# A change to a kernel

A Trainium2 kernel in raw Bass for eight cores. Each change is traced through the code before it is run; then its result is given, and at the end why.

## The inputs

From the reference program:

~~~python
kernel_name = 'mk_adaln_d1_jaxref_r8_9c6698'
~~~

The reference program's inputs, by name, type and shape, before any split over the cores:

~~~text
L0_attn_x: float32 [8, 1024, 128]
L0_attn_W_qk: float32 [128, 1024]
L0_attn_b_qk: float32 [1024]
L0_attn_W_v: float32 [128, 512]
L0_attn_b_v: float32 [512]
L0_attn_W_out: float32 [512, 128]
L0_attn_b_out: float32 [128]
L0_attn_ln_gamma: float32 [128]
L0_attn_ln_beta: float32 [128]
L0_ffn_W_lin: float32 [128, 128]
L0_ffn_b_lin: float32 [128]
L0_ffn_gate_w: float32 [8, 128]
L0_ffn_left: float32 [8, 128, 4]
L0_ffn_right: float32 [8, 4, 128]
L0_c: float32 [8, 128]
L0_wmod: float32 [128, 768]
~~~

## The kernel

This version passes the check below. Parts that the changes do not touch are left out, as marked.

~~~python
from contextlib import ExitStack
import concourse.bass as bass
from concourse import mybir
ALU = mybir.AluOpType
ACT = mybir.ActivationFunctionType
AX = mybir.AxisListType.X
F32 = mybir.dt.float32
F32R = mybir.dt.float32r
U32 = mybir.dt.uint32
I32 = mybir.dt.int32
P = 128
BANK = 512
N_CORES = 8
LN_EPS = 1e-5
RSQRT2 = 2 ** -0.5
GATE_FLOOR = 0.25
RSQRT_BITS = float(0x5F3759DF)
RSQRT_UNIT = 0.7235409043083311
RSQRT_FACTORS = [(-0.6537130386005559, 0.8935266390693527), (-3.069275774888926, 2.7565011067560543)]
STAGES = 8
def wait(eng, sem, value):
    if value > 0:
        eng.wait_ge(sem, value)
class Steps:
    def __init__(self, eng, sem):
        self.eng, self.sem, self.n = eng, sem, 0
    def did(self, instruction):
        self.n += 1
        return instruction.then_inc(self.sem, 1)
    def settle(self, n=None):
        self.eng.wait_ge(self.sem, self.n if n is None else n)
def build_adaln(nc, x, w_qk, b_qk, w_v, b_v, w_out, vectors, w_fused, right, c_col, wmod, out):
    S, D = x.shape
    H, DH = 8, w_v.shape[1] // 8
    E, R, _ = right.shape
    PAIRS = H // 2
    HALVES = S // BANK
    JT = S // P
    IT = BANK // P
    ER = E * R
    MODS = wmod.shape[1] // D
    SCALE = DH ** -0.5
    FW = D + E + ER
    SA, CA, GA, SB, CB, GB = range(MODS)
    UNITS = [(0, 0), (0, 1)] + [(p, 0) for p in range(1, PAIRS)] + [(p, 1) for p in range(1, PAIRS)]
    NU = len(UNITS)
    LAST = NU - 1
    STEPS = NU * JT
    GROUPS = STEPS // 2
    FINISHED = [max(n for n, (_, half) in enumerate(UNITS) if half == q) for q in range(HALVES)]
    FIRST = [min(n for n, (_, half) in enumerate(UNITS) if half == q) for q in range(HALVES)]
    LEAD = JT + 3
    RING = 8
    POOL_LAST = JT - 3
# ... lines 55 to 62 stand in the diff
            return ctx.enter_context(nc.sbuf_tensor(name, shape, dt))
        def sem(name):
            return ctx.enter_context(nc.semaphore(name))
        psum = ctx.enter_context(nc.psum_tensor("psum", [P, 8, BANK], F32))
        ps_rows, ps_rows2 = psum[:, 0:2, :], psum[:, 4:6, :]
        ps_o, ps_misc = psum[:, 6, :], psum[:, 7, :]
# ... lines 69 to 79 stand in the diff
            return psum[:, (2 if j < IT else 6) + j % 2, :]
        def qk_bank(p, k):
            return psum[:, 4 + k, :] if p == 0 else psum[:, 6 + k, :] if (p, k) in LATER[:EARLY] else ps_misc
        def rows_banks(r):
            return ps_rows2 if r < LEAD and r % 2 == 1 else ps_rows
# ... lines 85 to 90 stand in the diff
            return slice(q * IT, (q + 1) * IT)
        x_sb = sb("x_sb", [P, JT, D])
        xn = sb("xn", [P, JT, D])
        h_hi, h_lo = sb("h_hi", [P, S], F32R), sb("h_lo", [P, S], F32R)
# ... lines 95 to 116 left out
        ident = sb("ident", [P, P])
# ... lines 118 to 125 left out
        N_COLS = 5
        cols = sb("cols", [P, N_COLS])
        bc = sb("bc", [P, N_COLS, D])
        wf, wfb = sb("wf", [P, FW]), sb("wfb", [P, FW])
        right_bd, rightb = sb("right_bd", [P, IT, D]), sb("rightb", [P, IT, D])
        iota_u = sb("iota_u", [P, IT, E], U32)
        res = sb("res", [P, JT, D])
# ... lines 133 to 139 stand in the diff
            def __init__(self, name, tiles):
                self.st = sb(f"{name}_st", [P, tiles, 6])
                self.mv = sb(f"{name}_mv", [P, tiles, 2])
                self.ve, self.rt, self.rs = (sb(f"{name}_{n}", [P, tiles]) for n in ("ve", "rt", "rs"))
                self.tiles, self.last = tiles, 0
        norm_x = Norm("norm_x", JT)
        norm_y = [Norm(f"norm_y{q}", IT) for q in range(HALVES)]
        norm_2 = [Norm(f"norm_2{q}", IT) for q in range(HALVES)]
# ... lines 148 to 163 left out
        ff = [FeedForward(q) for q in range(HALVES)]
        def over_tiles(ap, n=IT):
            return ap.unsqueeze(1).broadcast_to([P, n, ap.shape[-1]])
# ... lines 167 to 172 left out
        ident_made, minus_made, rows_zeroed, right_zeroed, pool_own, bc_used = (
            sem(n) for n in ("ident_made", "minus_made", "rows_zeroed", "right_zeroed", "pool_own", "bc_used"))
        w_hi_made, w_lo_made, v_mm, v_made = (sem(n) for n in ("w_hi_made", "w_lo_made", "v_mm", "v_made"))
        silu_exp, silu_made, mod_mm, mod_made, cols_made, bc_turned, bc_made, res_made = (sem(n) for n in (
            "silu_exp", "silu_made", "mod_mm", "mod_made", "cols_made", "bc_turned", "bc_made", "res_made"))
        xn1st_made, xn2nd_made, x_scaled, x_turned, h_made, h_hi_made, ybias_mm, ybias_made = (
            sem(n) for n in ("xn1st_made", "xn2nd_made", "x_scaled", "x_turned", "h_made", "h_hi_made", "ybias_mm", "ybias_made"))
        h_lo_made = [sem(f"h_lo_made{q}") for q in range(HALVES)]
        first_hi_made = [sem(f"first_hi_made{k}") for k in range(4)]
        full_made, first_lo_made, qk_mm, hi_made, lo_made = (sem(n) for n in ("full_made", "first_lo_made", "qk_mm", "hi_made", "lo_made"))
        first_m_made = [sem(f"first_m_made{i}") for i in range(2)]
        m_landed = [sem(f"m_landed{i}") for i in range(2)]
        rows_mm, rows_max, mx_made, max_turned, mT_made = (sem(n) for n in (
            "rows_mm", "rows_max", "mx_made", "max_turned", "mT_made"))
        cols_mm, exp_done, weighed, summed, late_summed = (sem(n) for n in (
            "cols_mm", "exp_done", "weighed", "summed", "late_summed"))
        den_mm, den_copied, rden_made, o_copied, o_made, out_mm, y_added, dve_own = (sem(n) for n in (
            "den_mm", "den_copied", "rden_made", "o_copied", "o_made", "out_mm", "y_added", "dve_own"))
        y_rest_made, shift_mm, y_turned, x2_made, x2b_made, xn2_made, h2_turned, h2_made, fused_mm, fused_read = (sem(n) for n in (
            "y_rest_made", "shift_mm", "y_turned", "x2_made", "x2b_made", "xn2_made", "h2_turned", "h2_made", "fused_mm", "fused_read"))
        logits_made, router_exp_made, tw_made, tw_turned, twT_made, lora_mm, part_made, out_made, stored = (sem(n) for n in (
            "logits_made", "router_exp_made", "tw_made", "tw_turned", "twT_made", "lora_mm", "part_made", "out_made", "stored"))
        x_tiles = x.rearrange("(p t) d -> p t d", p=P)
        out_tiles = out.rearrange("(p t) d -> p t d", p=P)
        W_PARTS = [slice(0, 2 * P), slice(H * P, W), slice(2 * P, H * P)]
        def head_rows(head):
            return slice(head * DH, (head + 1) * DH)
        def bias(p, k):
            return (bias_k, bias_q)[k % 2][:, p:p + 1]
# ... lines 202 to 205 left out
        def weights(w, p, k):
            at = (2 * p + k % 2) * P
            return w[:, at:at + P]
        def stage_pairs(engine, at, landed):
            to, of = (w[:, at].rearrange("p (g n) -> p g n", n=2 * P) for w in (w_stage, w_qk))
            for here, there, n in ((0, DH, P), (P, 0, DH), (P + DH, 3 * DH, DH)):
                engine.dma_start(to[:, :, here:here + n], of[:, :, there:there + n]).then_inc(landed, 16)
# ... lines 213 to 223 left out
        def _(sp):
            sp.dma_start(x_sb[:, tiles_at(0), :], x_tiles[:, tiles_at(0), :]).then_inc(x_landed[0], 16)
            sp.dma_start(x_sb[:, tiles_at(1), :], x_tiles[:, tiles_at(1), :]).then_inc(x_landed[1], 16)
            sp.dma_start(wmod_sb[:], wmod).then_inc(wmod_landed, 16)
            sp.dma_start(w_stage[:, W_PARTS[1]], w_v).then_inc(wv_landed, 16)
            sp.dma_start(wo_sb[:], w_out.rearrange("(g p) n -> p g n", p=P)).then_inc(wo_landed, 16)
            sp.dma_start(bv_sb[:], b_v).then_inc(wo_landed, 16)
            sp.dma_start(vecs[:], vectors).then_inc(vecs_landed, 16)
            stage_pairs(sp, W_PARTS[2], wrest_landed)
            sp.dma_start(wf[:], w_fused).then_inc(wf_landed, 16)
            sp.wait_ge(right_zeroed, 1)
            for k in range(IT):
                sp.dma_start(right_bd[k * ER:(k + 1) * ER, k, :], right.rearrange("e r o -> (e r) o")).then_inc(right_landed, 16)
            def maxima(n):
                wait(sp, mT_made, n)
                wait(sp, cols_mm, (n - 1) * JT)
                wait(sp, rows_zeroed, 2)
                for head in range(2):
                    sp.dma_start(m_rows[n % 2][head * DH:head * DH + 1, :].rearrange("o (t n) -> o t n", n=P).bitcast(F32),
                                 mT[n % 2][head * IT:(head + 1) * IT, :].bitcast(F32)).then_inc(m_landed[n % 2], 16)
            def store(q):
                for i in range(2):
                    wait(sp, out_made, 1 if q == 0 else 3 + i * 2)
                    at = slice(q * IT + i * 2, q * IT + i * 2 + 2)
                    sp.dma_start(out_tiles[:, at, :], ff[q].x2b[:, i * 2:i * 2 + 2, :]).then_inc(stored, 16)
            for n in range(1, NU):
                maxima(n)
            for q in range(HALVES):
                store(q)
            sp.wait_ge(stored, 16 * 2 * HALVES)
        @block.gpsimd
        def _(pool):
            G = nc.gpsimd
# ... lines 257 to 263 left out
            for head in range(2):
                G.memset(minus[head * DH:head * DH + 1, :].bitcast(F32), -1.0).then_inc(minus_made, 1)
# ... lines 266 to 269 left out
            def weights_low(i):
                at = W_PARTS[i]
# ... lines 272 to 295 left out
            def residual(i):
                q, part = divmod(i, 3)
                at = tiles_at(q)
                if part == 0:
                    wait(pool, bc_made, 2)
                    wait(pool, xn1st_made if q == 0 else xn2nd_made, IT)
                    own.did(G.tensor_tensor(res[:, at, :], xn[:, at, :], over_tiles(bc[:, 1, :]), ALU.mult))
                elif part == 1:
                    own.settle()
                    own.did(G.tensor_tensor(res[:, at, :], res[:, at, :], x_sb[:, at, :], ALU.add))
                else:
                    own.settle()
                    G.tensor_tensor(res[:, at, :], res[:, at, :], over_tiles(bc[:, 2, :]), ALU.add).then_inc(res_made, 1)
            def add_bias(q):
                wait(pool, x2_made, (q + 1) * IT)
                wait(pool, bc_used, 2)
                G.tensor_tensor(ff[q].x2b, ff[q].x2, over_tiles(bc[:, 4, :]), ALU.add).then_inc(x2b_made, 1)
            def sum_step(n, t):
# ... lines 314 to 319 left out
                so_far = probs[n * JT % RING][:] if t == 1 else total
                G.tensor_tensor(total, so_far, probs[(n * JT + t) % RING][:], ALU.add).then_inc(summed, 1)
            for n in range(NU):
                if n >= 2:
# ... lines 324 to 334 stand in the diff
            act.dma_start(cT[:], c_col).then_inc(c_landed, 16)
            stage_pairs(act, W_PARTS[0], wqk_landed)
            for to, of, first in ((bias_k, 1, 0), (bias_k, 0, 1), (bias_q, 0, 0), (bias_q, 1, 1)):
                act.dma_start(to[head_rows(first), :], b_qk[head_rows(of), first::2], allow_slow_non_contiguous=True).then_inc(bias_landed, 16)
            act.wait_ge(c_landed, 16)
            A.activation(sig[:], cT[:], ACT.Exp, scale=-1.0).then_inc(silu_exp, 1)
            def split_w(i):
                A.copy(w_hi[:, W_PARTS[i]], w_stage[:, W_PARTS[i]]).then_inc(w_hi_made, 1)
            def h_high(q):
                wait(act, x_turned, q + 1)
                wait(act, mod_made, 1)
                A.activation(h_hi[:, tokens_at(q)], x_banks[0][q], ACT.Identity, scale=modT[:, CA:CA + 1], bias=modT[:, SA:SA + 1]).then_inc(h_hi_made, 1)
            def first_high(k):
                wait(act, qk_mm, qk_at(0, k))
                A.activation(high(0, k), qk_bank(0, k), ACT.Identity, bias=bias(0, k)).then_inc(first_hi_made[k], 1)
# ... lines 350 to 355 left out
            def make_high(i):
                p, k = LATER[i]
                wait(act, qk_mm, qk_at(p, k))
                A.activation(high(p, k), qk_bank(p, k), ACT.Identity, bias=bias(p, k)).then_inc(hi_made, 1)
            def v_copy(j):
                wait(act, v_mm, j + 1)
                A.copy(v[:, j, :], v_bank(j)).then_inc(v_made, 1)
            def factors_copy(i):
                wait(act, bc_turned, i + 1)
                some = slice(0, IT) if i == 0 else slice(IT, N_COLS)
                A.copy(bc[:, some, :], as_tiles(ps_misc[:, 0:(some.stop - some.start) * D])).then_inc(bc_made, 1)
            def o_copy(n):
                wait(act, weighed, (n + 1) * JT)
                wait(act, o_made, n)
                A.copy(o_sb[:], ps_o).then_inc(o_copied, 1)
            def den_copy(n):
                wait(act, den_mm, n + 1)
# ... lines 373 to 380 stand in the diff
            def weighted_copy(q):
                wait(act, tw_turned, q + 1)
                A.copy(ff[q].twT, tw_bank).then_inc(twT_made, 1)
            def exp_step(j):
# ... lines 385 to 387 left out
                elif j >= 4:
                    wait(act, first_lo_made, min(2 * (j - 3), 4 + EARLY))
                wait(act, cols_mm, j + 1)
                A.activation(probs[j % RING][:], scores(j).rearrange("p k n -> p (k n)"), ACT.Exp, scale=SCALE).then_inc(exp_done, 1)
# ... lines 392 to 417 left out
            A.copy(m_rows[0][0:1, :], first_max[0:1, :]).then_inc(first_m_made[0], 1)
            for g in range(GROUPS):
                n, part = divmod(g, IT)
# ... lines 421 to 424 left out
                        v_copy(j)
                if n >= 1 and part == 0:
                    o_copy(n - 1)
                    den_copy(n - 1)
                if g in BETWEEN:
# ... lines 430 to 438 stand in the diff
                wait(act, lora_mm, 2)
                wait(act, fused_read, IT)
# ... lines 441 to 454 stand in the diff
        def _(dve):
            V = nc.vector
            own = Steps(dve, dve_own)
# ... lines 458 to 463 stand in the diff
                    for k in range(norm.tiles):
                        own.did(V.bn_aggr(norm.mv[:, k, :], norm.st[:, k, :]))
                elif stage == 1:
                    own.did(V.tensor_scalar(norm.ve[:], norm.mv[:, :, 1], LN_EPS, None, ALU.add))
                elif stage == 2:
                    own.did(V.tensor_scalar(norm.rs[:].bitcast(I32), norm.ve[:].bitcast(I32), -0.5, RSQRT_BITS, ALU.mult, ALU.add))
                elif stage == 3:
                    own.did(V.tensor_tensor(norm.rt[:], norm.rs[:], norm.rs[:], ALU.mult))
                elif stage == 4:
                    own.did(V.scalar_tensor_tensor(out=norm.rt[:], in0=norm.rt[:], scalar=RSQRT_UNIT, in1=norm.ve[:], op0=ALU.mult, op1=ALU.mult))
                elif stage == 5:
                    for factor, (a, _) in zip((norm.ve, norm.rt), RSQRT_FACTORS):
                        own.did(V.scalar_tensor_tensor(out=factor[:], in0=norm.rt[:], scalar=a, in1=norm.rt[:], op0=ALU.add, op1=ALU.mult))
                else:
                    factor, (_, b) = ((norm.ve, norm.rt)[stage - 6], RSQRT_FACTORS[stage - 6])
                    own.did(V.scalar_tensor_tensor(out=norm.rs[:], in0=factor[:], scalar=b, in1=norm.rs[:], op0=ALU.add, op1=ALU.mult))
                norm.last = own.n
# ... lines 481 to 509 left out
            def gates(stage):
                mods, gate, col = ([tile[:, m:m + 1] for m in range(n)] for tile, n in ((modT, MODS), (gate_t, 2), (cols, N_COLS)))
                own.settle()
                if stage == 0:
                    own.did(V.tensor_scalar(mods[CB], mods[CB], 1.0, None, ALU.add))
                    for i, m in enumerate((GA, GB)):
                        own.did(V.tensor_scalar(gate[i], mods[m], -1.0, None, ALU.mult))
                if stage == 1:
                    for i, m in enumerate((GA, GB)):
                        own.did(V.tensor_tensor(gate[i], gate[i], mods[m], ALU.max))
                        own.did(V.tensor_scalar(mods[m], mods[m], 0.0, 2.0, ALU.is_ge, ALU.mult))
                if stage == 2:
                    for i, m in enumerate((GA, GB)):
                        own.did(V.tensor_scalar(gate[i], gate[i], GATE_FLOOR, None, ALU.max))
                        own.did(V.tensor_scalar(mods[m], mods[m], -1.0, None, ALU.add))
                if stage == 3:
                    for i, m in enumerate((GA, GB)):
                        own.did(V.tensor_tensor(mods[m], mods[m], gate[i], ALU.mult))
                if stage == 4:
                    own.did(V.tensor_scalar(col[0], mods[GA], vecs[:, 1:2], RSQRT2, ALU.mult, ALU.mult))
                    own.did(V.scalar_tensor_tensor(out=col[1], in0=mods[GA], scalar=RSQRT2, in1=mods[CA], op0=ALU.mult, op1=ALU.mult))
                    own.did(V.scalar_tensor_tensor(out=col[2], in0=mods[SA], scalar=vecs[:, 2:3], in1=mods[GA], op0=ALU.add, op1=ALU.mult))
                    own.did(V.tensor_copy(col[3], mods[GB]))
                    own.did(V.tensor_scalar(col[4], mods[GB], vecs[:, 3:4], None, ALU.mult))
                if stage == 5:
                    V.tensor_scalar(col[2], col[2], RSQRT2, None, ALU.mult).then_inc(cols_made, 1)
# ... lines 536 to 568 left out
            def reciprocal(n, i):
# ... lines 570 to 572 left out
                at = slice(i * P, (i + 1) * P)
# ... lines 574 to 579 left out
            def add_y(n):
                half = UNITS[n][1]
                y = y_acc[:, tokens_at(half)]
                wait(dve, out_mm, n + 1)
                wait(dve, y_added, n)
                if n == FIRST[half]:
                    V.tensor_scalar(y, ps_misc, y_bias[:], None, ALU.add).then_inc(y_added, 1)
                else:
                    V.tensor_tensor(y, ps_misc, y, ALU.add).then_inc(y_added, 1)
            def late_sum(t, at):
                j, total = LAST * JT + t, prob_sum[LAST % 2]
                wait(dve, exp_done, j + 1)
                wait(dve, *sums_before(j - 1))
                V.tensor_tensor(total[:, at], total[:, at], probs[j % RING][:, at], ALU.add).then_inc(late_summed, 1)
            def late_y(k, head):
                y, i = ff[1].yn[:, k, :], 2 * k + head
                if head == 0 and k == 0:
                    wait(dve, out_mm, NU)
# ... lines 598 to 644 stand in the diff
                own.settle()
                for k in range(IT):
                    own.did(V.max(c.top[:, k, :], c.lt[:, k, 0:E]))
                own.settle()
                V.tensor_tensor(c.lg, c.lt[:, :, 0:E], c.top[:, :, 0:1].broadcast_to([P, IT, E]), ALU.subtract).then_inc(logits_made, 1)
            def route(q):
                c = ff[q]
                for k in range(IT):
                    own.did(V.max_index(c.topi[:, k, :], c.top[:, k, :], c.lt[:, k, 0:E]))
                own.settle()
                own.did(V.tensor_tensor(c.sel0, iota_u[:], c.topi[:, :, 0:1].broadcast_to([P, IT, E]), ALU.is_equal))
                own.did(V.tensor_tensor(c.sel1, iota_u[:], c.topi[:, :, 1:2].broadcast_to([P, IT, E]), ALU.is_equal))
                own.settle()
                own.did(V.tensor_tensor(c.sel0, c.sel0, c.sel1, ALU.add))
                own.settle()
                wait(dve, router_exp_made, q + 1)
                own.did(V.tensor_tensor(c.sel0, c.sel0, c.ex, ALU.mult))
                chosen = own.n
                own.did(V.tensor_reduce(c.rsm, c.ex, AX, ALU.add))
                own.settle(chosen)
                V.tensor_tensor(c.tw.rearrange("p (t e r) -> p t e r", t=IT, r=R), c.lt[:, :, E:E + ER].rearrange("p t (e r) -> p t e r", r=R),
                                c.sel0.unsqueeze(3).broadcast_to([P, IT, E, R]), ALU.mult).then_inc(tw_made, 1)
            def read_rest(q):
                own.settle()
                own.did(V.reciprocal(ff[q].rrs, ff[q].rsm))
                for t in range(IT):
                    read_linear(q, t)
# ... lines 672 to 700 left out
            for g in range(GROUPS):
                n, part = divmod(g, IT)
# ... lines 703 to 706 left out
                if g - 1 in BETWEEN:
                    make_low(BETWEEN[g - 1])
                if 1 <= n < LAST and part in (1, 3):
                    reciprocal(n - 1, part - 1)
                if 2 * g + 1 + LEAD < STEPS:
                    row_max(2 * g + 1 + LEAD)
                if 2 <= n < LAST and part == 2:
                    add_y(n - 2)
                if n < LAST and part == 2:
# ... lines 716 to 724 stand in the diff
                if (n, part) == (LAST - 1, 3):
                    for k in range(IT):
                        y_moments(0, k)
                    y_norm(0)
                if (n, part) == (LAST, 0):
                    x2_norm(0)
                    for k in range(IT):
                        reciprocal(LAST - 1, k)
# ... lines 733 to 746 stand in the diff
            marks = []
            for i in range(IT + 2):
                if i < IT:
                    late_y(i, 0)
                    marks.append([own.n])
                if 1 <= i <= IT:
                    own.settle(marks[i - 1][0])
                    late_y(i - 1, 1)
                    marks[i - 1].append(own.n)
# ... lines 756 to 765 stand in the diff
            route(1)
            read_rest(1)
            for i in range(2):
                output(i)
        @block.tensor
        def _(pe):
            T = nc.tensor
            def x_turn(q):
                for k in range(IT):
                    wait(pe, xn1st_made if q == 0 else xn2nd_made, k + 1)
                    for banks in x_banks:
                        mm = T.transpose(banks[q][:, k * P:(k + 1) * P], xn[:, q * IT + k, :], ident[:])
                mm.then_inc(x_turned, 1)
# ... lines 779 to 790 left out
            def v_product(j):
                bank, at, toks = v_bank(j), W_PARTS[1], slice(j * P, (j + 1) * P)
# ... lines 793 to 802 left out
            def rows(r):
                n, i = row_at(r)
                pair, half = UNITS[n]
                q0, keys = half * BANK + i // 2 * P, tokens_at(i % 2)
                if i == 0:
                    high_there(pair, 0)
                    high_there(pair, 2 * half + 1)
                if i == 1:
                    high_there(pair, 2)
                wait(pe, rows_max, r - 1 if r < LEAD else r)
                for head in range(2):
                    at = head_rows(head)
                    mm = T.matmul(rows_banks(r)[:, head, :], q_hi[at, pair, q0:q0 + P], k_hi[at, pair, keys], start=True, stop=True)
                mm.then_inc(rows_mm, 1)
# ... lines 817 to 819 left out
            def turn_first_max():
                wait(pe, mx_made, 1)
                for i in range(2 * IT):
                    row = i // IT * DH
                    mm = T.matmul(first_max[row:row + 1, i % IT * P:(i % IT + 1) * P], mx[:, i:i + 1], ident[:], start=True, stop=True)
                mm.then_inc(max_turned, 1)
            def columns(j):
# ... lines 827 to 835 left out
                for i, (k_part, q_part) in enumerate(((k_hi, q_hi), (k_hi, q_lo), (k_lo, q_hi))):
                    for head in range(2):
                        at = head_rows(head)
# ... lines 839 to 845 left out
                for head in range(2):
                    at = head_rows(head)
                    mm = T.matmul(banks[:, head, :], minus[at, :], m_rows[n % 2][at, :], start=False, stop=True)
                mm.then_inc(cols_mm, 1)
            def weigh(j):
# ... lines 851 to 854 left out
                for head in range(2):
                    h = 2 * UNITS[n][0] + head
                    mm = T.matmul(ps_o[head * DH:(head + 1) * DH, :], v[:, t, h * DH:(h + 1) * DH],
                                  probs[j % RING][:, head * BANK:(head + 1) * BANK], start=(t == 0), stop=(t == JT - 1))
                mm.then_inc(weighed, 1)
            def denominators(n):
                wait(pe, *sums_before(n * JT + JT - 1))
                for head in range(2):
                    mm = T.matmul(ps_misc[head * DH:(head + 1) * DH, :], ones[:], prob_sum[n % 2][:, head * BANK:(head + 1) * BANK],
                                  start=True, stop=True)
                mm.then_inc(den_mm, 1)
            def project(n):
                wait(pe, o_made, n + 1)
                T.matmul(ps_misc, wo_sb[:, UNITS[n][0], :], oT[:], start=True, stop=True).then_inc(out_mm, 1)
            def late_denominators():
                for head in range(2):
                    wait(pe, late_summed, JT - 1 - POOL_LAST + head)
                    for k in range(IT):
                        at, i = head * BANK + k * P, 2 * k + head
                        mm = T.matmul(late_den[:, i:i + 1], prob_sum[LAST % 2][:, at:at + P], ones[:, 0:1], start=True, stop=True)
                mm.then_inc(den_mm, 1)
            def late_project():
                wait(pe, o_copied, NU)
                for k in range(IT):
                    for head in range(2):
                        at = head_rows(head)
                        mm = T.matmul(y_late[head][:, k * P:(k + 1) * P], o_sb[at, k * P:(k + 1) * P], wo_sb[at, UNITS[LAST][0], :], start=True, stop=True)
                mm.then_inc(out_mm, 1)
            def shift_product():
                wait(pe, bc_used, 1)
                T.matmul(ps_misc[:, 0:FW], modT[:, SB:SB + 1].broadcast_to([P, P]), wfb[:], start=True, stop=True).then_inc(shift_mm, 1)
            def turn_factors(some):
                wait(pe, cols_made, 1)
                for k in some:
                    at = slice(k % IT * D, (k % IT + 1) * D)
                    mm = T.transpose(ps_misc[:, at], cols[:, k:k + 1].broadcast_to([P, P]), ident[:])
                mm.then_inc(bc_turned, 1)
            def y_turn(q, k):
                T.transpose(y_tile(q, k), y_acc[:, q * BANK + k * P:q * BANK + (k + 1) * P], ident[:]).then_inc(y_turned, 1)
# ... lines 894 to 907 stand in the diff
                T.transpose(tw_bank, ff[q].tw, ident[:]).then_inc(tw_turned, 1)
            def experts(q):
                wait(pe, twT_made, q + 1)
                for i in range(2):
                    T.matmul(lora_bank(q, i), ff[q].twT, rightb[:, i * 2:i * 2 + 2, :].rearrange("p t d -> p (t d)"),
                             start=True, stop=True).then_inc(lora_mm, 1)
            def keep_warm(bank, n):
# ... lines 915 to 921 stand in the diff
                for m in range(n):
                    mm = T.matmul(bank[:, m:m + 1], wmod_sb[:, (first + m) * D:(first + m + 1) * D], sig[:], start=True, stop=True)
                mm.then_inc(mod_mm, 1)
            modulation(ps_misc, SA, 2)
# ... lines 926 to 946 left out
            for p in range(PAIRS):
                mm = T.matmul(late_mods[:, MODS:MODS + 1], wo_sb[:, p, :], bv_sb[:, p:p + 1], start=(p == 0), stop=(p == PAIRS - 1))
# ... lines 949 to 969 left out
            rows(8)
            pe.wait_ge(full_made, 5)
            turn_first_max()
            for r in range(9, LEAD):
                rows(r)
            pe.wait_ge(v_made, 4)
# ... lines 976 to 1007 stand in the diff
                    for k in range(IT):
                        y_turn(0, k)
                if g == 0:
                    pe.wait_ge(full_made, 5)
# ... lines 1012 to 1017 stand in the diff
                    pe.wait_ge(v_made, JT)
                else:
                    weigh(j - 2)
                    weigh(j - 1)
# ... lines 1022 to 1029 stand in the diff
                        pe.wait_ge(mT_made, n)
                    denominators(n - 1)
# ... lines 1032 to 1037 stand in the diff
                        pe.wait_ge(lo_made, 2 * n + 2)
# ... lines 1039 to 1052 stand in the diff
                y_turn(1, k)
            weigh(STEPS - 1)
            late_denominators()
# ... lines 1056 to 1063 stand in the diff
                fused(1, i)
# ... lines 1065 to 1070 stand in the diff
    return bank[:, k * F_STRIDE:(k + 1) * F_STRIDE]
def kernel(L0_attn_x, L0_attn_W_qk, L0_attn_b_qk, L0_attn_W_v, L0_attn_b_v, L0_attn_W_out, L0_attn_b_out,
           L0_attn_ln_gamma, L0_attn_ln_beta, L0_ffn_W_lin, L0_ffn_b_lin, L0_ffn_gate_w, L0_ffn_left,
           L0_ffn_right, L0_c, L0_wmod):
# ... lines 1075 to 1107 left out
~~~

## The check

Each version is built for the chip and then run in the instruction-level simulator with its race detector on. The run must end, and the outputs must be finite and agree with the reference within bounds. A version can fail by a data race, a semaphore race, a deadlock, NaN or inf, wrong values, a read of memory that it has not written, or a refusal by the build. The simulator fills memory that was never written with NaN and refuses most reads of bytes that still belong to an earlier tile. The race detector takes semaphore waits and drains, with what follows from them, as order. Queue order serves between TensorE's matmuls and transposes, except in the row-tile case below; on another engine it does not order a compute instruction's write after an earlier compute instruction's read, whatever the distance. It also counts as data races, when nothing orders them, two engines on one PSUM bank and 32-partition quadrant, reads included; two matmuls from different row tiles of one tiling mode into one bank and quadrant; and two Pool instructions in which different Q7 cores both read or both write the same 16 partitions, the cores being counted from each operand's start partition. A wait on an engine's compute instruction covers its earlier compute instructions. Most reads of SBUF or PSUM bytes last written under another tensor's name are refused, padding included.

## Change 1, to the kernel above

~~~diff
--- before.py
+++ after.py
@@ -55,8 +55,8 @@
     ROW_ORDER = list(range(0, JT, 2)) + list(range(1, JT, 2))
     LATER = [(1, 0), (1, 1), (1, 2), (2, 0), (2, 1), (2, 2), (3, 0), (3, 1), (3, 2), (1, 3), (2, 3), (3, 3)]
     EARLY = 2
-    BETWEEN = {3: 4, 5: 5, 7: 6, 9: 7, 11: 8, 13: 9, 17: 10, 21: 11}
-    BEHIND = {0: 2, 1: 3}
+    BETWEEN = {3: 4, 5: 5, 7: 6, 9: 7, 13: 9, 17: 10, 21: 11}
+    BEHIND = {0: 2, 1: 3, 11: 8}
     assert D == P and 2 * DH == P and JT == 2 * IT and ER * IT == P and HALVES == 2
     with ExitStack() as ctx:
         def sb(name, shape, dt=F32):
@@ -69,11 +69,12 @@
         x_banks = [psum[:, 2, :], psum[:, 3, :]], [psum[:, 0, :], psum[:, 1, :]]
         late_mods = psum[:, 2, :]
         first_max = psum[:, 6, :]
-        f_banks = [psum[:, 0, :], psum[:, 1, :]]
+        f_banks = [[psum[:, 0, :], psum[:, 1, :]], [psum[:, 3, :], psum[:, 4, :]]]
+        small = psum[:, 0, 0:8 * IT]
         y_late = [psum[:, 3, :], psum[:, 4, :]]
         late_den = ps_misc[:, 0:2 * IT]
         tw_bank = psum[:, 5, 0:P]
-        warm_bank = psum[:, 4, :]
+        warm_bank = psum[:, 5, :]
         def scores(j):
             return psum[:, 2 + j % 2 * 2:4 + j % 2 * 2, :]
         def v_bank(j):
@@ -85,6 +86,8 @@
         def row_at(r):
             n, i = divmod(r, JT)
             return n, ROW_ORDER[i]
+        def h2_bank(q, i):
+            return ps_misc[:, i * 2 * P:(i + 1) * 2 * P] if q == 0 else f_banks[1][i][:, 0:2 * P]
         def y_tile(q, k):
             return psum[:, 1 + q, k * P:(k + 1) * P]
         def tiles_at(q):
@@ -133,7 +136,7 @@
         shift_bias = sb("shift_bias", [P, E + ER])
         late_rden = sb("late_rden", [P, 2 * IT])
         def lora_bank(q, i):
-            return ps_o[:, i * 2 * P:(i + 1) * 2 * P] if q == 0 else psum[:, 2 + i, 0:2 * P]
+            return ps_o[:, i * 2 * P:(i + 1) * 2 * P] if q == 0 else psum[:, 2 - i, 0:2 * P]
         def as_tiles(bank):
             return bank.rearrange("p (t d) -> p t d", d=D)
         class Norm:
@@ -324,11 +327,13 @@
                     normalize(n - 2)
                 for t in range(1, JT if n < LAST else POOL_LAST + 1):
                     sum_step(n, t)
-                    if 4 <= n <= 6 and t in (3, 6):
-                        residual(2 * (n - 4) + (t == 6))
+                    if 4 <= n <= 6 and t == 4:
+                        residual(n - 4)
+            for i in range(3, 6):
+                residual(i)
+            add_bias(1)
             pool.wait_ge(part_made, IT)
             G.tensor_tensor(ff[0].x2b, ff[0].x2b, ff[0].yn, ALU.add).then_inc(out_made, 1)
-            add_bias(1)
         @block.scalar
         def _(act):
             A = nc.scalar
@@ -373,8 +378,8 @@
                 wait(act, rden_made, n * IT)
                 A.copy(den_sb[:], ps_misc).then_inc(den_copied, 1)
             def h2_copy(q, i):
-                wait(act, h2_turned, q * 2 + i + 1)
-                A.copy(ff[q].h2T[:, i * 2 * P:(i + 1) * 2 * P], f_banks[i][:, 0:2 * P]).then_inc(h2_made, 1)
+                wait(act, h2_turned, 2 if q == 0 else i + 3)
+                A.copy(ff[q].h2T[:, i * 2 * P:(i + 1) * 2 * P], h2_bank(q, i)).then_inc(h2_made, 1)
             def router_exp(q):
                 wait(act, logits_made, q + 1)
                 A.activation(ff[q].ex, ff[q].lg, ACT.Exp).then_inc(router_exp_made, 1)
@@ -430,9 +435,9 @@
                     make_high(BETWEEN[g])
                 if g in BEHIND:
                     make_high(BEHIND[g])
-                if (n, part) in ((3, 3), (4, 3)):
-                    factors_copy(n - 3)
-                if (n, part) == (LAST, 2):
+                if (n, part) in ((2, 3), (3, 3)):
+                    factors_copy(n - 2)
+                if (n, part) == (LAST, 1):
                     for i in range(2):
                         h2_copy(0, i)
             def output_part():
@@ -441,14 +446,14 @@
                 for t in range(IT):
                     A.activation(ff[0].yn[:, t, :], as_tiles(lora_bank(0, t // 2))[:, t % 2, :], ACT.Identity,
                                  scale=ff[0].rrs[:, t:t + 1]).then_inc(part_made, 1)
+            router_exp(0)
             act.wait_ge(y_turned, 2 * IT)
             A.copy(ff[1].yn, as_tiles(psum[:, 2, :])).then_inc(y_rest_made, 1)
             o_copy(LAST)
-            router_exp(0)
             weighted_copy(0)
-            output_part()
             for i in range(2):
                 h2_copy(1, i)
+            output_part()
             router_exp(1)
             weighted_copy(1)
         @block.vector
@@ -458,6 +463,29 @@
             def moments(norm, tiles, first=0, n=IT):
                 for k in range(n):
                     own.did(V.bn_stats(norm.st[:, first + k, :], tiles[:, k, :]))
+            def inverse_std_psum(norm, stage):
+                ve, rs, rt, first, second = (small[:, i * IT:(i + 1) * IT] for i in range(5))
+                own.settle(norm.last if stage else None)
+                if stage == 0:
+                    for k in range(IT):
+                        own.did(V.bn_aggr(norm.mv[:, k, :], norm.st[:, k, :]))
+                elif stage == 1:
+                    own.did(V.tensor_scalar(ve, norm.mv[:, :, 1], LN_EPS, None, ALU.add))
+                elif stage == 2:
+                    for to in (rs, norm.rs[:]):
+                        own.did(V.tensor_scalar(to.bitcast(I32), ve.bitcast(I32), -0.5, RSQRT_BITS, ALU.mult, ALU.add))
+                elif stage == 3:
+                    own.did(V.tensor_tensor(norm.ve[:], rs, norm.rs[:], ALU.mult))
+                elif stage == 4:
+                    for to in (rt, norm.rt[:]):
+                        own.did(V.scalar_tensor_tensor(out=to, in0=norm.ve[:], scalar=RSQRT_UNIT, in1=ve, op0=ALU.mult, op1=ALU.mult))
+                elif stage == 5:
+                    for factor, (a, _) in zip((first, second), RSQRT_FACTORS):
+                        own.did(V.scalar_tensor_tensor(out=factor, in0=rt, scalar=a, in1=norm.rt[:], op0=ALU.add, op1=ALU.mult))
+                else:
+                    factor, (_, b) = ((first, second)[stage - 6], RSQRT_FACTORS[stage - 6])
+                    own.did(V.scalar_tensor_tensor(out=norm.rs[:], in0=factor, scalar=b, in1=norm.rs[:], op0=ALU.add, op1=ALU.mult))
+                norm.last = own.n
             def inverse_std(norm, stage):
                 own.settle(norm.last if stage else None)
                 if stage == 0:
@@ -598,47 +626,51 @@
                     wait(dve, y_rest_made, 1)
                 own.did(V.scalar_tensor_tensor(out=y, in0=y_late[head][:, k * P:(k + 1) * P], scalar=late_rden[:, i:i + 1],
                                                in1=y, op0=ALU.mult, op1=ALU.add))
+            def y_at(q, k):
+                return y_tile(0, k) if q == 0 else ff[1].yn[:, k, :]
+            def x2_at(q, k):
+                return y_tile(0, k) if q == 0 else ff[1].x2[:, k, :]
             def y_moments(q, k):
                 if q == 0:
                     wait(dve, y_turned, IT)
-                own.did(V.bn_stats(norm_y[q].st[:, k, :], y_tile(q, k) if q == 0 else ff[q].yn[:, k, :]))
+                own.did(V.bn_stats(norm_y[q].st[:, k, :], y_at(q, k)))
             def y_norm(q):
                 c, norm = ff[q], norm_y[q]
                 for stage in range(STAGES):
-                    inverse_std(norm, stage)
+                    (inverse_std_psum if q == 0 else inverse_std)(norm, stage)
                     if 1 <= stage <= IT:
                         k = stage - 1
-                        own.did(V.scalar_tensor_tensor(out=c.yn[:, k, :], in0=y_tile(q, k) if q == 0 else c.yn[:, k, :],
+                        own.did(V.scalar_tensor_tensor(out=y_at(q, k), in0=y_at(q, k),
                                                        scalar=norm.mv[:, k, 0:1], in1=bc[:, 0, :], op0=ALU.subtract, op1=ALU.mult))
                 own.settle()
                 wait(dve, res_made, q + 1)
                 for i in range(IT + 1):
                     if i < IT:
-                        V.scalar_tensor_tensor(out=c.x2[:, i, :], in0=c.yn[:, i, :], scalar=norm.rs[:, i:i + 1],
+                        V.scalar_tensor_tensor(out=x2_at(q, i), in0=y_at(q, i), scalar=norm.rs[:, i:i + 1],
                                                in1=res[:, q * IT + i, :], op0=ALU.mult, op1=ALU.add).then_inc(x2_made, 1)
                     if i >= 1:
                         wait(dve, x2_made, q * IT + i)
-                        own.did(V.bn_stats(norm_2[q].st[:, i - 1, :], c.x2[:, i - 1, :]))
+                        own.did(V.bn_stats(norm_2[q].st[:, i - 1, :], x2_at(q, i - 1)))
             def x2_norm(q):
                 c, norm = ff[q], norm_2[q]
                 for stage in range(STAGES):
-                    inverse_std(norm, stage)
+                    (inverse_std_psum if q == 0 else inverse_std)(norm, stage)
                     if 1 <= stage <= IT:
                         k = stage - 1
-                        V.tensor_scalar(c.yn[:, k, :], c.x2[:, k, :], norm.mv[:, k, 0:1], None, ALU.subtract).then_inc(xn2_made, 1)
+                        V.tensor_scalar(c.yn[:, k, :], x2_at(q, k), norm.mv[:, k, 0:1], None, ALU.subtract).then_inc(xn2_made, 1)
                     if stage == IT + 1 and q == 0:
-                        own.did(V.tensor_tensor(c.x2b, c.x2, over_tiles(bc[:, 4, :]), ALU.add))
+                        own.did(V.tensor_tensor(c.x2b, as_tiles(psum[:, 1, :]), over_tiles(bc[:, 4, :]), ALU.add))
                 own.settle()
             def read_router(q, t):
                 c, i, k = ff[q], t // 2, t % 2
                 wait(dve, fused_mm, q * 2 + i + 1)
-                own.did(V.scalar_tensor_tensor(out=c.lt[:, t, :], in0=f_tile(f_banks[i], k)[:, D:FW], scalar=norm_2[q].rs[:, t:t + 1],
+                own.did(V.scalar_tensor_tensor(out=c.lt[:, t, :], in0=f_tile(f_banks[q][i], k)[:, D:FW], scalar=norm_2[q].rs[:, t:t + 1],
                                                in1=shift_bias[:], op0=ALU.mult, op1=ALU.add))
             def read_linear(q, t):
                 c, i, k = ff[q], t // 2, t % 2
                 if q == 1:
                     wait(dve, x2b_made, 1)
-                V.scalar_tensor_tensor(out=c.x2b[:, t, :], in0=f_tile(f_banks[i], k)[:, 0:D], scalar=norm_2[q].rs[:, t:t + 1],
+                V.scalar_tensor_tensor(out=c.x2b[:, t, :], in0=f_tile(f_banks[q][i], k)[:, 0:D], scalar=norm_2[q].rs[:, t:t + 1],
                                        in1=c.x2b[:, t, :], op0=ALU.mult, op1=ALU.add).then_inc(fused_read, 1)
             def logits(q):
                 c = ff[q]
@@ -716,9 +748,9 @@
                     max_rows(n + 1)
                 if 1 <= n < LAST and part in (1, 3):
                     reciprocal(n - 1, part)
-                if n in (2, 3) and part < 3:
-                    gates((n - 2) * 3 + part)
-                if (n, part) == (5, 0):
+                if n in (0, 1) and part < 3:
+                    gates(n * 3 + part)
+                if (n, part) == (4, 0):
                     gated_weights()
                 if (n, part) == (5, 3):
                     scaled_weights()
@@ -733,14 +765,15 @@
                     normalize(LAST - 1)
                 if (n, part) == (LAST, 2):
                     add_y(LAST - 2)
-            add_y(LAST - 1)
+                    for k in range(IT):
+                        read_router(0, k)
+                    logits(0)
             for t in range(POOL_LAST + 1, JT - 1):
                 late_sum(t, slice(0, 2 * BANK))
+            add_y(LAST - 1)
             for head in range(2):
                 late_sum(JT - 1, slice(head * BANK, (head + 1) * BANK))
-            for k in range(IT):
-                read_router(0, k)
-            logits(0)
+            route(0)
             wait(dve, den_mm, LAST + 1)
             own.did(V.reciprocal(late_rden[:], late_den))
             own.settle()
@@ -756,10 +789,9 @@
                 if i >= 2:
                     own.settle(marks[i - 2][1])
                     y_moments(1, i - 2)
-            route(0)
-            read_rest(0)
             y_norm(1)
             x2_norm(1)
+            read_rest(0)
             for k in range(IT):
                 read_router(1, k)
             logits(1)
@@ -894,14 +926,14 @@
             def h2_turn(q, i):
                 for k in range(2):
                     wait(pe, xn2_made, q * IT + i * 2 + k + 1)
-                    mm = T.transpose(f_banks[i][:, k * P:(k + 1) * P], ff[q].yn[:, i * 2 + k, :], ident[:])
+                    mm = T.transpose(h2_bank(q, i)[:, k * P:(k + 1) * P], ff[q].yn[:, i * 2 + k, :], ident[:])
                 mm.then_inc(h2_turned, 1)
             def fused(q, i):
                 wait(pe, bc_used, 2)
                 wait(pe, h2_made, q * 2 + i + 1)
                 for k in range(2):
                     at = slice((i * 2 + k) * P, (i * 2 + k + 1) * P)
-                    mm = T.matmul(f_tile(f_banks[i], k)[:, 0:FW], ff[q].h2T[:, at], wfb[:], start=True, stop=True)
+                    mm = T.matmul(f_tile(f_banks[q][i], k)[:, 0:FW], ff[q].h2T[:, at], wfb[:], start=True, stop=True)
                 mm.then_inc(fused_mm, 1)
             def weighted_turn(q):
                 wait(pe, tw_made, q + 1)
@@ -915,7 +947,7 @@
                 for _ in range(n):
                     T.matmul(bank, ident[:], over_tiles(ident[:]), start=True, stop=True)
             pe.wait_ge(ident_made, 1)
-            keep_warm(f_banks[0], 4)
+            keep_warm(f_banks[0][0], 4)
             pe.wait_ge(wmod_landed, 16)
             pe.wait_ge(silu_made, 1)
             def modulation(bank, first, n):
@@ -976,32 +1008,38 @@
             for g in range(GROUPS):
                 n, part = divmod(g, IT)
                 j = 2 * g
-                if j + LEAD < STEPS:
+                if 0 < g and j + LEAD < STEPS:
                     rows(j + LEAD)
                 columns(j)
                 if g == 0:
-                    pe.wait_ge(rows_max, LEAD)
+                    pe.wait_ge(rows_max, LEAD - 1)
                 columns(j + 1)
-                if j + 1 + LEAD < STEPS:
+                if g == 0:
+                    rows(LEAD)
+                elif j + 1 + LEAD < STEPS:
                     rows(j + 1 + LEAD)
                 if part == 1 and 1 <= n <= 5:
                     pe.wait_ge(den_copied, n)
                     qk_product(BETWEEN[g])
-                if part == 2 and n >= 2:
+                if part == 2 and 2 <= n < LAST:
                     if n <= 5:
                         pe.wait_ge(lo_made, n + 5 if n > 2 else 6)
                     else:
                         pe.wait_ge(den_copied, n)
                     project(n - 2)
-                if part == 3 and n <= 2:
+                if part == 3 and n <= 1:
                     pe.wait_ge(mT_made, n + 1)
                     qk_product(BETWEEN[g])
-                if part == 3 and n in (3, 4):
+                if part == 3 and n in (2, 3):
                     pe.wait_ge(mT_made, n + 1)
-                    turn_factors(range(0, IT) if n == 3 else range(IT, N_COLS))
+                    turn_factors(range(0, IT) if n == 2 else range(IT, N_COLS))
                 if part == 3 and n == 5:
                     pe.wait_ge(mT_made, n + 1)
                     shift_product()
+                if part == 3 and n == LAST:
+                    pe.wait_ge(rden_made, (LAST - 1) * IT + 1)
+                    for i in range(2):
+                        fused(0, i)
                 if part == 3 and n == 6:
                     pe.wait_ge(y_added, FINISHED[0] + 1)
                     pe.wait_ge(rows_max, STEPS)
@@ -1012,6 +1050,7 @@
                     v_product(4)
                     pe.wait_ge(full_made, 6)
                     v_product(5)
+                    rows(LEAD + 1)
                     for i in range(6, JT):
                         pe.wait_ge(v_made, i - 1)
                         v_product(i)
@@ -1022,8 +1061,8 @@
                 if part == 0 and n >= 1:
                     if n <= 3:
                         pe.wait_ge(lo_made, 2 * n + 1)
-                    elif n <= 5:
-                        pe.wait_ge(bc_made, n - 3)
+                    elif n == 4:
+                        pe.wait_ge(bc_made, 2)
                     elif n == 6:
                         pe.wait_ge(bc_used, 2)
                     else:
@@ -1032,6 +1071,8 @@
                 if g in BEHIND:
                     if g == 1:
                         pe.wait_ge(lo_made, 1)
+                    if g > 1:
+                        pe.wait_ge(bc_made, 1)
                     qk_product(BEHIND[g])
                 if part == 2 and n < LAST:
                     if n < 2:
@@ -1039,14 +1080,16 @@
                     else:
                         pe.wait_ge(y_added, n - 1)
                     turn_max(n + 1)
-                if (n, part) == (LAST, 2):
+                if (n, part) == (LAST, 1):
+                    pe.wait_ge(den_copied, LAST)
                     for i in range(2):
                         h2_turn(0, i)
+                if (n, part) == (LAST, 2):
+                    pe.wait_ge(h2_made, 2)
+                    project(LAST - 2)
                 if (n, part) == (LAST, 3):
                     pe.wait_ge(y_added, LAST - 1)
                     project(LAST - 1)
-                    for i in range(2):
-                        fused(0, i)
             weigh(STEPS - 2)
             pe.wait_ge(y_added, LAST)
             for k in range(IT):
@@ -1056,8 +1099,7 @@
             late_project()
             weighted_turn(0)
             experts(0)
-            wait(pe, fused_read, IT)
-            keep_warm(f_banks[0], 7)
+            keep_warm(warm_bank, 5)
             for i in range(2):
                 h2_turn(1, i)
             for i in range(2):
@@ -1065,6 +1107,7 @@
             keep_warm(warm_bank, 2)
             weighted_turn(1)
             pe.wait_ge(y_rest_made, 1)
+            pe.wait_ge(fused_read, IT)
             experts(1)
 F_STRIDE = 256
 def f_tile(bank, k):
~~~

### Trace

**Step 1. The hunks in order.**
- Tables: index 8 leaves `BETWEEN[11]` and enters `BEHIND[11]`.
- Banks: `f_banks` gains 3 and 4 for q=1, `small` lies in bank 0, `warm_bank` becomes 5, `h2_bank` is new, and `lora_bank(1,i)` becomes bank 2-i.
- Pool: residuals 0 to 2 run at t==4 of n=4..6, 3 to 5 after the loop, and `add_bias(1)` goes before the `out_made` add.
- Scalar: `h2_copy` waits and banks, `factors_copy` at (2,3) and (3,3), `h2_copy(0)` at (7,1), tail reordered.
- Vector: `inverse_std_psum`, y and x2 of q=0 kept in bank 1, gates at n=0,1, `read_router(0)`, `logits(0)`, `route(0)` earlier, `read_rest(0)` later.
- Tensor: `rows` in g=0, `turn_factors` at (2,3) and (3,3), a `bc_made` wait before `qk_product(BEHIND[g])`, `h2_turn(0)`/`fused(0)` moved, final waits.

**Step 2. Constants.** The unit list gives NU=8, LAST=7, JT=8, IT=4, STEPS=64, LEAD=11, FINISHED[0]=4. Group g has n=g//4 and part=g%4, so g=11 is (2,3).

**Step 3. Rows at g=0.** `columns(1)` writes banks 4 and 5. The last odd row below LEAD is r=9, and `rows_max` at LEAD-1=10 covers it. Row 10 uses banks 0 and 1. `rows(11)` waits for `rows_max` 11, and `rows(12)` for 12, which `row_max(11)` can supply during g=0. The part of the vector group that calls it is not fully printed, but nothing visible conflicts.

**Step 4. The new PSUM scratch.** Does any vector instruction take two PSUM tensors? Stage 3 reads `rs` (PSUM) and `norm.rs` (SBUF). Stage 4 reads `norm.ve` and PSUM `ve`. Stage 5 reads `rt` and `norm.rt`. Stages 6 and 7 read one factor and `norm.rs`. Each has one PSUM tensor, within the Trainium skill's PSUM page rule, and all written dtypes are 4-byte. Each stage settles on the preceding one. Row 63 was the last use of banks 0 and 1 by `rows`; `pe.wait_ge(rows_max, STEPS)` precedes `y_turn(0,k)`, and the vector engine waits for `y_turned` 4.

**Step 5. Does `fused(0)` overwrite banks 0 and 1 too soon?** `xn2_made` 4 comes at stage 4, while stages 5 to 7 still read `small`, and the x2b add still reads bank 1. The new line `pe.wait_ge(rden_made, (LAST - 1) * IT + 1)` asks for 25. Units 0 to 5 give 24, so 25 is the first `reciprocal(6,k)`, issued after `x2_norm(0)`. That wait covers the earlier vector instructions.

**Step 6. Bank 7 at n=7.** `denominators(6)` is copied by `den_copy(6)`, `den_copied` 7, awaited before `h2_turn(0,i)`. `project(5)` then follows `h2_made` 2. `add_y(5)` gives `y_added` 6, awaited before `project(6)`. These accesses are ordered.

**Step 7. Factors at g=11, tensor side.** The part 3 block now has
`if part == 3 and n in (2, 3):` → `pe.wait_ge(mT_made, n + 1)`, `turn_factors(range(0, IT) ...)`.
With n=2 this raises `bc_turned` to 1. Later in the same trip:
`if g in BEHIND:` → `if g > 1: pe.wait_ge(bc_made, 1)` → `qk_product(BEHIND[g])`.
So product 8, LATER[8]=(3,2), is issued only after `bc_made` reaches 1. The wait serves bank 7, which both turned factors and product 8 use (`qk_bank` gives `ps_misc` for index 8, as EARLY is 2).

**Step 8. Factors at g=11, scalar side.** The printed order is:
`if g in BEHIND: make_high(BEHIND[g])`
`if (n, part) in ((2, 3), (3, 3)): factors_copy(n - 2)`.
At g=11 this is `make_high(8)` first, then `factors_copy(0)`. `make_high(8)` begins with `wait(act, qk_mm, qk_at(3, 2))`. `factors_copy(0)` is the instruction that carries the first `.then_inc(bc_made, 1)`.

**Step 9. Can either side advance?** Is there another source of `bc_made`? The only printed increment is in `factors_copy`, called for i=0 and i=1. Its consumers wait for at most 2, which fits exactly two increments. The second call stands at g=15, behind the blocked scalar queue.
Could `qk_at(3,2)` already be met? Its body is not printed, but it must be the count that covers product (3,2), since the copy reads that product. Indices 0 to 7 have gone out in `BEHIND`, `BETWEEN` and the early ones, and index 9 belongs to g=13, after this point on the tensor queue.
The scalar queue is strict FIFO, so the copy cannot pass the wait.
The cycle is: scalar waits for `qk_mm` of product 8; tensor waits for `bc_made` 1 before product 8; `bc_made` 1 lies behind the scalar wait.

**Step 10. Is this new?** Before, product 8 came at g=11 without a factor wait, and `factors_copy(0)` came at g=15, where neither table has an entry. At g=0 and g=1 no `bc_made` wait applies. At g=15 `factors_copy(1)` has no `make_high` before it. Only g=11 closes the loop.

**Step 11. Remaining tail.** `h2_turn(1)` to banks 3 and 4 follows `late_y` through `xn2_made`. `experts(1)` into banks 2 and 1 follows `y_rest_made` and `fused_read` 4. `keep_warm` on bank 5 follows `twT_made` 1.
One ordering is loosened. The Pool `out_made` increment used to precede `add_bias(1)`, whose `x2b_made` the vector engine awaits in `read_linear(1)`. Now `add_bias(1)` comes first, so no printed line orders that increment before those of `output(i)`, and `store(0)` waits for only 1. The body of `output` is left out. This would be a possible semaphore race near the end.

**Step 12. Weighing.** The cycle at g=11 holds on every schedule and is met long before the output stage. The loosened `out_made` order lies after it and partly rests on unseen lines. The forecast is a hang, with the scalar engine in `make_high(8)` and the tensor engine at `pe.wait_ge(bc_made, 1)`.

Verdict before the run: it deadlocks (chance of passing: 2 in 100).

### Result

The version deadlocked.

~~~text
DeadlockException: Deadlock detected!
simulate(): machine quiescent with 12 timeline(s) still parked — deadlock:
  Core 0: PE waits for ACT, ACT waits for PE.
  Core 0: PE is stuck at I-2004 (EventSemaphore, just before kernel.py:813): bc_made (Sem128) is 0 and must be >= 1. ACT I-535 (TensorCopy, kernel.py:371) would add 1, but comes 1 instruction after I-533, where ACT is stuck; 1 more instruction would add to it.
  Core 0: ACT is stuck at I-533 (Activation, kernel.py:364): qk_mm (Sem146) is 12 and must be >= 13. PE I-2007 (Matmult, kernel.py:818) would add 1, but comes 3 instructions after I-2004, where PE is stuck; 3 more instructions would add to it.
  Core 0: SP is stuck at I-84 (EventSemaphore, just before kernel.py:245): mT_made (Sem157) is 3 and must be >= 4. DVE I-1010 (TensorCopy, kernel.py:596) would add 1, but comes 17 instructions after I-981, where DVE is stuck; 3 more in
~~~

## Trying a fix

Steps 7 to 9 found it: PE I-2004 needs bc_made 1, while ACT I-533, `make_high(8)`, needs qk_mm 13 ahead of `factors_copy(0)`, I-535. The copies must precede the `BEHIND` copy. Step 11's loosened out_made order is mended too, by a vector wait before `output`.

~~~diff
--- before.py
+++ after.py
@@ -434,8 +434,8 @@
                 if g in BETWEEN:
                     make_high(BETWEEN[g])
+                if (n, part) in ((2, 3), (3, 3)):
+                    factors_copy(n - 2)
                 if g in BEHIND:
                     make_high(BEHIND[g])
-                if (n, part) in ((2, 3), (3, 3)):
-                    factors_copy(n - 2)
                 if (n, part) == (LAST, 1):
                     for i in range(2):
@@ -798,4 +798,5 @@
             route(1)
             read_rest(1)
+            wait(dve, out_made, 1)
             for i in range(2):
                 output(i)
~~~

At g=11 `factors_copy(0)` now needs only `turn_factors`, which precedes the tensor wait, so product 8 can follow. The wait for out_made 1 places the increments of `output` after Pool's; Pool's add needs nothing the vector engine does later. Bank 7 is next used at n=3 after lo_made 7, likely index 8. The risk left is in unprinted lines, such as the place of `make_low(8)`, and in faults behind the deadlock. Chance of passing: 80 in 100.

The patched version passed the check.

The run confirms the two hunks together; neither was tested alone, and the patched version was not run on a chip. Moving the `factors_copy` lines cures the cycle. The wait for `out_made` cures the looser order of step 11, unproven since `output` is left out, and gives up the overlap of `output(0)` and `output(1)` with Pool's add. Another cure would be a separate semaphore for that add. The link of `lo_made` 7 to index 8 was a guess at left-out lines.

## Why change 1 failed

The rule that decides it is that each queue stops at its own unmet wait, so an increment placed behind that wait cannot be given. The code gives the order, and the Trainium skill's PSUM page calls the ScalarE queue strict FIFO. Before the change, no `bc_made` wait stood ahead of product 8, and `factors_copy(0)` came at g=15, with no `make_high` in that trip. A chip would hang as well (not run).

The trace in hindsight. The forecast of the trace was right. Steps 7 to 9 decided it, by setting the tensor order against the scalar order, and they hold.

Step 9 left the unprinted `qk_at(3,2)` value open; the message settles it as 13. Steps 3, 5 and 11 leaned partly on left-out bodies (`row_max`, `reciprocal`, `output`). The stopped run got past step 3's waits at g=0 without a report; the patched version ran to the end, so it also met the wait for `rden_made` of step 5 with no race reported.

Step 11's suspicion stays open. An increment that a wait did not count is safe when it comes after the wait or after the increments that the wait counted. The patched version orders the increments of `output` after Pool's through the vector wait. Whether the detector would have reported the order without it was not run.

To carry over. When a change adds a semaphore wait before an instruction on one engine, find the instruction that gives the increment and read what stands ahead of it on its own queue, in the same loop trip or an earlier one. If any of that needs the guarded instruction, directly or through other engines, they deadlock.
